# A change to a kernel

A Trainium2 kernel in Tile for eight cores. Each change is traced through the code before it is run; then its result is given, and at the end why.

## The inputs

From the reference program:

~~~python
kernel_name = 'mk_adaln_ffn_d1_seqx_r4_4d2ea3'
~~~

The reference program's inputs, by name, type and shape, before any split over the cores:

~~~text
x: bfloat16 [8, 256, 512]
cond_2048: bfloat16 [8, 512]
L0_cond_W_emb: bfloat16 [512, 1024]
L0_cond_b_emb: bfloat16 [1024]
L0_cond_g_norm: bfloat16 [512]
L0_cond_W_qkv: bfloat16 [512, 1536]
L0_cond_g_q: bfloat16 [32]
L0_cond_g_k: bfloat16 [32]
L0_cond_W_out: bfloat16 [512, 512]
L0_ffn_w1: bfloat16 [1408, 512]
L0_ffn_w2: bfloat16 [512, 1408]
L0_ffn_w3: bfloat16 [1408, 512]
~~~

## The kernel

This version passes the check below. Parts that the changes do not touch are left out, as marked.

~~~python
from contextlib import ExitStack
from concourse import mybir
from concourse.kernels.custom_comms.operand import get_peer_info
from concourse.libnrt import ArmIdentity
BF16 = mybir.dt.bfloat16
F16 = mybir.dt.float16
F32 = mybir.dt.float32
I32 = mybir.dt.int32
ALU = mybir.AluOpType
ACT = mybir.ActivationFunctionType
AX = mybir.AxisListType
ENG = mybir.EngineType
CORES = ("core_a", "core_b", "hbm")
GROUPS = [list(range(8))]
MAGIC = 1536.0
NW = 1408 * 512
SAFE_LOGIT = 70.0
CHUNKS = [(0, 0, 8, 44, 0), (1, 0, 8, 44, 352), (2, 0, 5, 88, 704), (2, 5, 3, 88, 1144)]
PIECES = [(0, slice(0, 256)), (0, slice(256, 512)), (1, slice(0, 256)), (1, slice(256, 512))]
def input_shard_spec():
    return {
        "x": (CORES, None, None),
        "cond_2048": (CORES, None),
        "L0_ffn_w1": (CORES, None),
        "L0_ffn_w2": (CORES, None),
        "L0_ffn_w3": (CORES, None),
    }
def kernel(tc, ins, outs):
# ... lines 29 to 31 left out
    wqkv_d, gq_d, gk_d, wout_d = ins["L0_cond_W_qkv"], ins["L0_cond_g_q"], ins["L0_cond_g_k"], ins["L0_cond_W_out"]
    w1_d, w2_d, w3_d = ins["L0_ffn_w1"], ins["L0_ffn_w2"], ins["L0_ffn_w3"]
    out = outs[0]
    logical_pa = {a.logical: a.pa for a in (ArmIdentity(k, n=128) for k in range(128))}
    with ExitStack() as stack, tc.sbuf_pool(name="c", bufs=1) as cp, \
# ... lines 37 to 41 left out
        cvec = cp.tile([4, 128], BF16, name="cvec")
        nc.scalar.dma_start(out=cvec[:], in_=cond_d[0].rearrange("(a b) -> a b", b=128))
        x_sb = cp.tile([128, 2, 512], BF16, name="x_sb")
        nc.sync.dma_start(out=x_sb[:], in_=x_d[0].rearrange("(t p) d -> p t d", p=128))
        gvec = cp.tile([12, 128], BF16, name="gvec")
        nc.scalar.dma_start(out=gvec[0:4, :], in_=gn_d[:].rearrange("(a b) -> a b", b=128))
        nc.scalar.dma_start(out=gvec[4:12, :], in_=bemb_d[:].rearrange("(a b) -> a b", b=128))
        wemb = cp.tile([128, 4, 1024], BF16, name="wemb")
# ... lines 50 to 52 left out
        wqkv = cp.tile([128, 4, 1536], BF16, name="wqkv")
        wq_r = wqkv_d[:, :].rearrange("(b p) c -> p b c", p=128)
        def load_qk(h):
            for c in range(2):
                cs = slice(c * 512 + h * 256, c * 512 + h * 256 + 256)
                nc.sync.dma_start(out=wqkv[:, :, cs], in_=wq_r[:, :, cs])
        w13s = cp.tile([88, 2, 2, 512], BF16, name="w13s")
        w2s = cp.tile([64, 1408], BF16, name="w2s")
        load_qk(0)
        nc.sync.dma_start(out=w13s[:, 0], in_=w1_d[:, :].rearrange("(i p) d -> p i d", p=88))
        nc.sync.dma_start(out=w13s[:, 1], in_=w3_d[:, :].rearrange("(i p) d -> p i d", p=88))
        load_qk(1)
        w2f = cp.tile([128, 704], BF16, name="w2f")
        nc.sync.dma_start(out=w2f[:], in_=w2_d[:, :].flatten().rearrange("(p f) -> p f", p=128))
        nc.sync.dma_start(out=wqkv[:, :, 1024:1536], in_=wq_r[:, :, 1024:1536])
        nc.sync.dma_start(out=w2s[:], in_=w2_d[:, :])
        wout = cp.tile([128, 4, 512], BF16, name="wout")
        nc.sync.dma_start(out=wout[:], in_=wout_d[:, :].rearrange("(b p) c -> p b c", p=128))
        warm = cp.tile([128, 512], BF16, name="warm")
        nc.vector.memset(warm[:], 0.0)
        onesb = cp.tile([128, 128], BF16, name="onesb")
        nc.vector.memset(onesb[:], 1.0)
        ident = cp.tile([128, 128], BF16, name="ident")
        nc.gpsimd.affine_select(out=ident[:], in_=onesb[:], pattern=[[-1, 128]], compare_op=ALU.is_equal,
                                fill=0.0, base=0, channel_multiplier=1)
        qvec = cp.tile([2, 4, 32], BF16, name="qvec")
        nc.gpsimd.dma_start(out=qvec[0:1], in_=gq_d[None, None, :].broadcast_to([1, 4, 32]))
        nc.gpsimd.dma_start(out=qvec[1:2], in_=gk_d[None, None, :].broadcast_to([1, 4, 32]))
        grow = cp.tile([1, 2, 32], BF16, name="grow")
        nc.gpsimd.dma_start(out=grow[:, 0, :], in_=gq_d[None, :])
        nc.gpsimd.dma_start(out=grow[:, 1, :], in_=gk_d[None, :])
        ones = cp.tile([128, 128], F32, name="ones")
        nc.vector.memset(ones[:], 1.0)
        eps6 = cp.tile([128, 1], F32, name="eps6")
        nc.vector.memset(eps6[:], 1e-6)
        magic = cp.tile([128, 1], F32, name="magic")
        nc.vector.memset(magic[:], MAGIC)
        nmagic = cp.tile([128, 1], F32, name="nmagic")
        nc.vector.memset(nmagic[:], -MAGIC)
        ident16 = cp.tile([128, 128], F16, name="ident16")
        nc.gpsimd.tensor_copy(out=ident16[:], in_=ident[:])
        ind = cp.tile([128, 28], BF16, name="ind")
        nc.vector.memset(ind[:], 0.0)
        e128 = cp.tile([128, 4, 32], BF16, name="e128")
        nc.vector.memset(e128[:], 1.0 / 32)
        e4 = cp.tile([128, 4], BF16, name="e4")
        nc.vector.memset(e4[:], 1.0 / 32)
        e5 = cp.tile([128, 4], BF16, name="e5")
        nc.gpsimd.affine_select(out=e5[:], in_=e4[:], pattern=[[-32, 4]], compare_op=ALU.is_ge,
                                fill=0.0, base=0, channel_multiplier=1)
        nc.gpsimd.affine_select(out=ind[:, 12:16], in_=e5[:], pattern=[[32, 4]], compare_op=ALU.is_ge,
                                fill=0.0, base=31, channel_multiplier=-1)
        e6 = cp.tile([128, 4, 32], BF16, name="e6")
        nc.gpsimd.affine_select(out=e6[:], in_=e128[:], pattern=[[-32, 4], [0, 32]], compare_op=ALU.is_ge,
                                fill=0.0, base=0, channel_multiplier=1)
        blk = cp.tile([128, 4, 32], BF16, name="blk")
        nc.gpsimd.affine_select(out=blk[:], in_=e6[:], pattern=[[32, 4], [0, 32]], compare_op=ALU.is_ge,
                                fill=0.0, base=31, channel_multiplier=-1)
        ones_big = cp.tile([16, 512], F16, name="ones_big")
        nc.vector.memset(ones_big[:], 1.0)
        bc = cp.tile([16, 4, 4, 32], F16, name="bc")
        nc.gpsimd.affine_select(out=bc[:].rearrange("p a b c -> p (a b) c"),
                                in_=ones_big[:].rearrange("p (a c) -> p a c", c=32),
                                pattern=[[-1, 16], [0, 32]],
                                compare_op=ALU.is_equal, fill=0.0, base=0, channel_multiplier=1)
        sums = cp.tile([128, 3], F32, name="sums")
        nc.vector.memset(sums[:], 0.0)
        v_sb = cp.tile([128, 2, 16, 33], BF16, name="v_sb")
        nc.gpsimd.memset(v_sb[:, :, :, 32:33], 1.0)
        nc.scalar.preload_act_table_set("natural_log_exp_and_others")
        def keep_warm(n, pool=None, tag="s"):
            w_ps = (pool or ps).tile([128, 512], F32, name="w_ps", tag=tag)
            for _ in range(n):
                nc.tensor.matmul(w_ps[:], lhsT=warm[:, 0:128], rhs=warm[:], start=True, stop=True)
        keep_warm(8)
        ssq = cp.tile([128, 2], F32, name="ssq")
        xr = cp.tile([128, 2, 512], BF16, name="xr")
        xrs = cp.tile([128, 2], F32, name="xrs")
        xln = cp.tile([128, 2], F32, name="xln")
        junk = wk.tile([128, 2, 512], BF16, name="junk", tag="junk")
# ... lines 133 to 137 left out
        c_ps = pt.tile([128, 4], BF16, name="c_ps", tag="t")
        nc.tensor.transpose(c_ps[:], cvec[:], ident[0:4, 0:4])
        keep_warm(1)
        cond_b = cp.tile([128, 4], BF16, name="cond_b")
        nc.vector.tensor_copy(out=cond_b[:], in_=c_ps[:])
        xT_ps = [pt.tile([128, 4, 128], BF16, name="xT_ps", tag="t") for _ in range(2)]
        xT = cp.tile([128, 4, 256], BF16, name="xT")
        xnT = cp.tile([128, 4, 256], BF16, name="xnT")
        ss_ps = [pq.tile([128, 4], F32, name="ss_ps", tag="q") for _ in range(2)]
        def matvec(i):
            for c in range(4):
                for b in range(4):
                    nc.tensor.matmul(ss_ps[i][:, c:c + 1],
                                     lhsT=wemb[:, b, i * 512 + c * 128:i * 512 + (c + 1) * 128],
                                     rhs=cond_b[:, b:b + 1], start=b == 0, stop=b == 3)
        def xflip(t):
            nc.vector.tensor_scalar(out=xr[:, t, :], in0=x_sb[:, t, :], scalar1=xrs[:, t:t + 1], scalar2=None,
                                    op0=ALU.mult)
            for b in range(4):
                nc.tensor.transpose(xT_ps[t][:, b, :], xr[:, t, b * 128:(b + 1) * 128], ident[:])
            if t == 0:
                nc.scalar.copy(out=xT[:, :, 0:128], in_=xT_ps[0][:])
# ... lines 160 to 166 left out
        g_ps = pt.tile([128, 12], BF16, name="g_ps", tag="t")
        nc.tensor.transpose(g_ps[:], gvec[:], ident[0:12, 0:12])
        gb = cp.tile([128, 12], F32, name="gb")
        nc.vector.tensor_copy(out=gb[:], in_=g_ps[:])
        ss = cp.tile([128, 8], F32, name="ss")
        nc.vector.tensor_tensor(out=ss[:, 0:4], in0=ss_ps[0][:], in1=gb[:, 4:8], op=ALU.add)
        nc.vector.tensor_tensor(out=ss[:, 4:8], in0=ss_ps[1][:], in1=gb[:, 8:12], op=ALU.add)
        a_sc = cp.tile([128, 4], F32, name="a_sc")
        nc.vector.scalar_tensor_tensor(out=a_sc[:], in0=ss[:, 0:4], scalar=1.0, in1=gb[:, 0:4],
                                       op0=ALU.add, op1=ALU.mult)
        q_ps = pt.tile([128, 2], BF16, name="q_ps", tag="t")
# ... lines 178 to 182 left out
        gq_b = cp.tile([128, 2], F32, name="gq_b")
        nc.vector.tensor_copy(out=gq_b[:], in_=q_ps[:])
        gqk = cp.tile([128, 1], F32, name="gqk")
        nc.vector.scalar_tensor_tensor(out=gqk[:], in0=gq_b[:, 0:1], scalar=32 ** -0.5, in1=gq_b[:, 1:2],
                                       op0=ALU.mult, op1=ALU.mult)
        gprod = cp.tile([1, 32], F32, name="gprod")
        gmax = cp.tile([1, 1], F32, name="gmax")
        flag = cp.tile([1, 1], I32, name="flag")
        def flag_of():
            nc.vector.tensor_tensor(out=gprod[:], in0=grow[:, 0, :], in1=grow[:, 1, :], op=ALU.mult)
            nc.vector.tensor_reduce(out=gmax[:], in_=gprod[:], axis=AX.X, op=ALU.max, apply_absolute_value=True)
            nc.vector.tensor_scalar(out=flag[:], in0=gmax[:], scalar1=32 ** 0.5, scalar2=SAFE_LOGIT, op0=ALU.mult,
                                    op1=ALU.is_gt)
        def abs_sum(eng, src, col):
            p, n = src.shape
            if eng is nc.scalar:
                junk2 = wk.tile([128, 1024], BF16, name="junk2", tag="junk2")
                nc.scalar.activation(out=junk2[0:p, 0:n], in_=src, func=ACT.Abs, accum_out=sums[0:p, col:col + 1])
            else:
                nc.vector.tensor_reduce(out=sums[0:p, col:col + 1], in_=src, axis=AX.X, op=ALU.add,
                                        apply_absolute_value=True)
        qk_ps, qk_sb, qkn_sb, rms, rstds, pTs, sq_sb, bc_pss = {}, {}, {}, {}, {}, {}, {}, {}
        o_tok = cp.tile([128, 2, 512], BF16, name="o_tok")
        oT = cp.tile([128, 4, 256], BF16, name="oT")
        def proj(g, h):
            if h == 0:
                if g < 2:
                    qk_ps[g] = pq.tile([128, 512], F32, name="qk_ps", tag="q")[:]
                else:
                    qk_ps[g] = pt.tile([128, 512], F32, name="qk_ps2", tag="t")[:]
            for b in range(4):
                nc.tensor.matmul(qk_ps[g][:, h * 256:(h + 1) * 256],
                                 lhsT=wqkv[:, b, h * 512 + g * 128:h * 512 + (g + 1) * 128],
                                 rhs=xnT[:, b, :], start=b == 0, stop=b == 3)
        def evac(g, eng):
            qk_sb[g] = cp.tile([128, 512], BF16, name=f"qk_sb{g}")
            if eng is nc.scalar:
                nc.scalar.copy(out=qk_sb[g][:], in_=qk_ps[g])
            else:
                nc.vector.tensor_copy(out=qk_sb[g][:], in_=qk_ps[g])
        def squares(g, eng):
            sq_sb[g] = wk.tile([128, 512], BF16, name="sq", tag="sq")
            eng.tensor_tensor(out=sq_sb[g][:], in0=qk_sb[g][:], in1=qk_sb[g][:], op=ALU.mult)
        def direct_squares(g):
            sq_sb[g] = wk.tile([128, 512], BF16, name="sq", tag="sq")
            nc.scalar.activation(out=sq_sb[g][:], in_=qk_ps[g], func=ACT.Square)
        def direct_ln(g):
            if g == 0:
                rstds["ms"] = ps.tile([128, 2, 512], F32, name="ms_ps", tag="s")
            ms_ps = rstds["ms"][:, g, :]
            nc.tensor.matmul(ms_ps, lhsT=blk[:].rearrange("p a b -> p (a b)"), rhs=sq_sb[g][:], start=True,
                             stop=True)
            rstds["ln", g] = wk.tile([128, 512], F32, name="dln", tag="dln")
            nc.scalar.activation(out=rstds["ln", g][:], in_=ms_ps, func=ACT.Ln, bias=eps6[:])
        def direct_exp(g):
            rstds["d", g] = wk.tile([128, 512], F32, name="drs", tag="drs")
            nc.scalar.activation(out=rstds["d", g][:], in_=rstds["ln", g][:], func=ACT.Exp, scale=-0.5)
        def sumsq(g):
            if g == 2:
                rms[1] = pt.tile([16, 256], F32, name="rms_ps", tag="t")
            for h in range(2):
                o = 12 - 4 * (2 * h + g % 2)
                nc.tensor.matmul(rms[1][:], lhsT=ind[:, o:o + 16], rhs=sq_sb[g][:, h * 256:(h + 1) * 256],
                                 start=(g == 2 and h == 0), stop=(g == 3 and h == 1))
        def rstd_of(half):
            rln = wk.tile([16, 256], F32, name="rln", tag="rln")
            nc.scalar.activation(out=rln[:], in_=rms[half][:], func=ACT.Ln, bias=eps6[0:16, :])
            rstd = cp.tile([16, 256], F16, name=f"rstd{half}")
            nc.scalar.activation(out=rstd[:], in_=rln[:], func=ACT.Exp, scale=-0.5)
            rstds[half] = rstd
        v_pss = {}
        def vproj(t, bs=(0, 1, 2, 3)):
            if bs[0] == 0:
                v_pss[t] = (pt if t else pq).tile([128, 512], F32, name="v_ps2", tag="t" if t else "q")
            for b in bs:
                nc.tensor.matmul(v_pss[t][:], lhsT=xnT[:, b, t * 128:(t + 1) * 128], rhs=wqkv[:, b, 1024:1536],
                                 start=b == 0, stop=b == 3)
        def vevac(t):
            nc.vector.tensor_copy(out=v_sb[:, t, :, 0:32], in_=v_pss[t][:].rearrange("p (h d) -> p h d", d=32))
        def spread(g):
            bc_ps = (pq if g == 2 else pt).tile([128, 512], F32, name="bc_ps", tag="q" if g == 2 else "t")
            bc_pss[g] = bc_ps
            for h in range(2):
                nc.tensor.matmul(bc_ps[:, h * 256:(h + 1) * 256],
                                 lhsT=bc[:, 2 * h + g % 2].rearrange("p a b -> p (a b)"), rhs=rstds[g // 2][:],
                                 start=True, stop=True)
        def qknorm(g):
            src, scl = (qk_ps[g], rstds["d", g]) if g < 2 else (qk_sb[g], bc_pss[g])
            qkn = cp.tile([128, 512], BF16, name=f"qkn{g}")
            qkn_sb[g] = qkn
            nc.vector.scalar_tensor_tensor(out=qkn[:, 0:256], in0=src[:, 0:256], scalar=gqk[:, 0:1],
                                           in1=scl[:, 0:256], op0=ALU.mult, op1=ALU.mult)
            nc.vector.tensor_tensor(out=qkn[:, 256:512], in0=src[:, 256:512], in1=scl[:, 256:512], op=ALU.mult)
        def scores(g, pr):
            qkn = qkn_sb[g]
            s_ps = ps.tile([128, 2, 2, 256], F32, name="s_ps", tag="s")
            for kt in range(2):
                for i in range(2):
                    r = 32 * (2 * pr + i)
                    nc.tensor.matmul(s_ps[:, i, kt, :], lhsT=qkn[r:r + 32, 256 + kt * 128:256 + (kt + 1) * 128],
                                     rhs=qkn[r:r + 32, 0:256], start=True, stop=True)
            pT = wk.tile([128, 2, 2, 256], BF16, name="pT", tag="pT", bufs=4)
            nc.scalar.activation(out=pT[:].rearrange("p i k q -> p (i k q)"),
                                 in_=s_ps[:].rearrange("p i k q -> p (i k q)"), func=ACT.Exp)
            for t in range(2):
                pTs["all", g, pr, t] = pT[:, :, :, t * 128:(t + 1) * 128]
            for i in range(2):
                for kt in range(2):
                    for t in range(2):
                        pTs[g, 2 * pr + i, kt, t] = pT[:, i, kt, t * 128:(t + 1) * 128]
        s2_pss = {}
        def scores2(pr, t):
            s_ps = ps.tile([128, 2, 2, 2, 128], F32, name="s_ps", tag="s")
            for gg in range(2):
                qkn = qkn_sb[2 + gg]
                for kt in range(2):
                    for i in range(2):
                        r = 32 * (2 * pr + i)
                        nc.tensor.matmul(s_ps[:, i, gg, kt, :],
                                         lhsT=qkn[r:r + 32, 256 + kt * 128:256 + (kt + 1) * 128],
                                         rhs=qkn[r:r + 32, t * 128:(t + 1) * 128], start=True, stop=True)
            s2_pss[pr, t] = s_ps
        def weigh2(pr, t):
            s_ps = s2_pss[pr, t]
            pT = wk.tile([128, 2, 2, 2, 128], BF16, name="pT2", tag="pT2", bufs=4)
            nc.scalar.activation(out=pT[:].rearrange("p i g k q -> p (i g k q)"),
                                 in_=s_ps[:].rearrange("p i g k q -> p (i g k q)"), func=ACT.Exp)
            for gg in range(2):
                pTs["all", 2 + gg, pr, t] = pT[:, :, gg]
            for i in range(2):
                for kt in range(2):
                    for gg in range(2):
                        pTs[2 + gg, 2 * pr + i, kt, t] = pT[:, i, gg, kt, :]
        o_pss, m_pss = {}, {}
        def pv(t, gs, pool, tag):
            if tag == "s":
                both = pool.tile([128, 2, 512], F32, name="o_ps", tag=tag)
                o_ps = both[:, 0, 0:264].rearrange("p (g j d) -> p g j d", g=2, d=33)
                m_pss[1] = both[:, 1, 0:8].rearrange("p (r f) -> p r f", f=1)
            else:
                o_ps = pool.tile([128, len(gs), 4, 33], F32, name="o_ps", tag=tag)[:]
            o_pss[t, gs] = o_ps
            for k, g in enumerate(gs):
                for j in range(4):
                    for kt in range(2):
                        nc.tensor.matmul(o_ps[:, k, j, 0:33], lhsT=pTs[g, j, kt, t], rhs=v_sb[:, kt, 4 * g + j, :],
                                         start=kt == 0, stop=kt == 1)
        rcs = {}
        def invert(t, gs):
            n = len(gs)
            rcs[t, gs] = wk.tile([128, n, 4, 1], F32, name=f"rc{n}", tag=f"rc{n}")
            nc.vector.reciprocal(out=rcs[t, gs][:], in_=o_pss[t, gs][:, :, :, 32:33])
        def normalise(t, gs):
            o_ps, n = o_pss[t, gs], len(gs)
            if (t, gs) not in rcs:
                invert(t, gs)
            rc = rcs[t, gs]
            nc.vector.tensor_tensor(
                out=o_tok[:, t, gs[0] * 128:(gs[-1] + 1) * 128].rearrange("p (j d) -> p j d", d=32),
                in0=o_ps[:, :, :, 0:32].rearrange("p g j d -> p (g j) d"),
                in1=rc[:].rearrange("p g j o -> p (g j) o").broadcast_to([128, 4 * n, 32]), op=ALU.mult)
        def flip(t, gs, eng=None):
            oT_ps = pt.tile([128, len(gs), 128], BF16, name="oT_ps", tag="t")
            for k, g in enumerate(gs):
                nc.tensor.transpose(oT_ps[:, k, :], o_tok[:, t, g * 128:(g + 1) * 128], ident[:])
            dst = oT[:, gs[0]:gs[-1] + 1, t * 128:(t + 1) * 128]
            if eng is nc.scalar:
                nc.scalar.copy(out=dst, in_=oT_ps[:])
            else:
                nc.vector.tensor_copy(out=dst, in_=oT_ps[:])
        def exp_below_max(t, g, pr, s_ps):
# ... lines 354 to 360 left out
            mx = wk.tile([128, 2, 128], BF16, name="mx", tag="mx")
            for i in range(2):
                nc.vector.tensor_reduce(out=mx[:, i], in_=sv[i].rearrange("p k q -> p q k"), axis=AX.X, op=ALU.max)
            mxT = wk.tile([128, 8, 32], BF16, name="mxT", tag="mxT")
            nc.vector.transpose(out=mxT[:].rearrange("p a b -> p (a b)"), in_=mx[:].rearrange("p a b -> p (a b)"))
            m4 = wk.tile([128, 8], BF16, name="m4", tag="m4")
            nc.vector.tensor_reduce(out=m4[:], in_=mxT[:], axis=AX.X, op=ALU.max)
            for h in (64, 32):
                up_half = wk.tile([64, 8], BF16, name="up_half", tag="up_half")
                nc.vector.tensor_copy(out=up_half[0:h, :], in_=m4[h:2 * h, :])
                nc.vector.tensor_tensor(out=m4[0:h, :], in0=m4[0:h, :], in1=up_half[0:h, :], op=ALU.max)
            mrep = wk.tile([128, 8, 32], BF16, name="mrep", tag="mrep")
            for b in range(4):
                nc.vector.tensor_copy(out=mrep[32 * b:32 * b + 32], in_=m4[0:32, :, None].broadcast_to([32, 8, 32]))
            mrow = wk.tile([128, 2, 1, 128], BF16, name="mrow", tag="mrow")
            nc.vector.transpose(out=mrow[:].rearrange("p i o q -> p (i o q)"),
                                in_=mrep[:].rearrange("p a b -> p (a b)"))
            low = wk.tile([128, 2, 2, 128], F32, name="low", tag="low")
# ... lines 379 to 382 left out
        def max_fallback(t):
            with tc.If(unsafe > 0, preferred_fallthrough_block=False):
                s_ps = [(pt if t else pq).tile([128, 256], F32, name="sm_ps", tag="t" if t else "q")[:]
                        for _ in range(2)]
                for g in range(4):
                    for pr in range(2):
                        exp_below_max(t, g, pr, s_ps)
        pay13 = [cp.tile([128, 2, 2, 4, 44], BF16, name="pay130"), cp.tile([128, 2, 4, 88], BF16, name="pay131")]
        pay2 = cp.tile([128, 11, 64], BF16, name="pay2")
        wall13 = [cp.tile([128, 8, 2, 4, n], BF16, name=f"wall13{i}") for i, n in enumerate((44, 44, 88))]
        wall2 = cp.tile([128, 8, 11, 64], BF16, name="wall2")
        mean = cp.tile([128, 4], F32, name="mean")
        nmean = cp.tile([128, 4], F32, name="nmean")
        rmean = cp.tile([128, 4], F32, name="rmean")
        every = [cp.tile([128, 8, n], F32, name=f"every{n}") for n in (2, 1)]
        wqs = {}
        def send_sums(i):
            src = sums[:, 0:2] if i == 0 else sums[:, 2:3]
            inc = cc.remote_dma_broadcast_einops(every[i][:], src, remote_sem=cc.sems[4 + i],
                                                 repeat="R p f -> S p R f")
            cc.wait_inc(cc.sems[4 + i], inc, acquire=[every[i][:]])
        def means_sum(i):
            if i == 0:
                m_pss[i] = pt.tile([128, 8, 2], F32, name="m_ps", tag="t")[:]
            nc.tensor.matmul(m_pss[i], lhsT=ones[:], rhs=every[i][:], start=True, stop=True)
        def means(i):
            cs = slice(0, 2) if i == 0 else slice(2, 3)
            if i == 0:
                means_sum(i)
            m_ps = m_pss[i]
            nc.vector.tensor_reduce(out=mean[:, cs], in_=m_ps.rearrange("p r f -> p f r"), axis=AX.X, op=ALU.add)
            nc.vector.tensor_scalar(out=mean[:, cs], in0=mean[:, cs], scalar1=1.0 / NW, scalar2=1e-5, op0=ALU.mult,
                                    op1=ALU.max)
            nc.vector.tensor_scalar(out=nmean[:, cs], in0=mean[:, cs], scalar1=-1.0, scalar2=None, op0=ALU.mult)
            nc.vector.reciprocal(out=rmean[:, cs], in_=mean[:, cs])
        wcls = {}
        def wclip13(i, w):
            if w == 0:
                wcls[i] = wk.tile([88, 2, 512], BF16, name="wcl", tag="wcl")
                wqs[i] = wk.tile([88, 2, 512], F16, name="wq", tag="wq")
            nc.vector.tensor_scalar(out=wcls[i][:, w], in0=w13s[:, w, i], scalar1=mean[0:88, w:w + 1],
                                    scalar2=nmean[0:88, w:w + 1], op0=ALU.min, op1=ALU.max)
        def wround13(i, w, eng):
            eng.tensor_scalar(out=wqs[i][:, w], in0=wcls[i][:, w], scalar1=rmean[0:88, w:w + 1],
                              scalar2=MAGIC, op0=ALU.mult, op1=ALU.add)
        wt_pss = {}
        def wflip13(i):
            wt_ps = wt_pss[i] = pt.tile([128, 2, 4, 88], F16, name="wt_ps", tag="t")
            for w in range(2):
                for b in range(4):
                    nc.tensor.transpose(wt_ps[:, w, b, :], wqs[i][:, w, b * 128:(b + 1) * 128], ident16[0:88, 0:88])
        def wevac13(i, eng):
            wt_ps = wt_pss[i]
            if i == 0:
                dst = pay13[0][:].rearrange("p q w b c -> p q (w b) c")
                src = wt_ps[:].rearrange("p w b (q c) -> p q (w b) c", q=2)
            else:
                dst, src = (z[:].rearrange("p w b c -> p (w b c)") for z in (pay13[1], wt_ps))
            if eng is nc.scalar:
                nc.scalar.activation(out=dst, in_=src, func=ACT.Identity, bias=nmagic[:])
            else:
                nc.vector.tensor_scalar(out=dst, in0=src, scalar1=MAGIC, scalar2=None, op0=ALU.subtract)
        def wquant2():
            wcl2 = cp.tile([64, 1408], BF16, name="wcl2")
            wq2 = cp.tile([64, 2, 8, 88], F16, name="wq2")
            nc.vector.tensor_scalar(out=wcl2[:], in0=w2s[:], scalar1=mean[0:64, 2:3], scalar2=nmean[0:64, 2:3],
                                    op0=ALU.min, op1=ALU.max)
            cl = wcl2[:].rearrange("p (r i c) -> p i r c", i=2, c=88)
            for dst, src in ((wq2[:, 0].rearrange("p r (a c) -> p (r a c)", c=44).rearrange(
                    "p (q r c) -> p q r c", q=2, c=44), cl[:, 0].rearrange("p r (q c) -> p q r c", c=44)),
                    (wq2[:, 1], cl[:, 1])):
                nc.gpsimd.tensor_scalar(out=dst, in0=src, scalar1=rmean[0:64, 2:3], scalar2=MAGIC, op0=ALU.mult,
                                        op1=ALU.add)
            wqs[2] = wq2
        def wflip2():
            wt_ps = pt.tile([128, 11, 64], F16, name="wt2_ps", tag="t")
            src = wqs[2][:].rearrange("p i r c -> p (i r c)")
            for j in range(11):
                nc.tensor.transpose(wt_ps[:, j, :], src[:, j * 128:(j + 1) * 128], ident16[0:64, 0:64])
            nc.scalar.activation(out=pay2[:].rearrange("p j c -> p (j c)"), in_=wt_ps[:].rearrange("p j c -> p (j c)"),
                                 func=ACT.Identity, bias=nmagic[:])
        walls = (*wall13, wall2)
        def send_weight(*ks):
            for k in ks:
                src = (pay13[0][:, 0], pay13[0][:, 1], pay13[1][:], pay2[:])[k]
                dst = walls[k]
                pat = "p r j c -> p r (j c)" if k == 3 else "p r w b c -> p r (w b c)"
                inc = cc.remote_dma_broadcast_einops(dst[:].rearrange(pat), src.rearrange(pat.replace(" r", "")),
                                                     remote_sem=cc.sems[k], repeat="R p f -> S p R f")
                cc.wait_inc(cc.sems[k], inc, acquire=[dst[:]])
        fins = [cp.tile([128, cs.stop - cs.start], BF16, name=f"fin{k}") for k, (_, cs) in enumerate(PIECES)]
        st = [dict(), dict()]
        def outproj(t, i, gs):
            tk = slice(t * 128, (t + 1) * 128)
            if gs[0] == 0:
                if t == 0 and i:
                    y_ps = ps.tile([128, 2, 512], F32, name="y_ps", tag="s")[:, 0, 0:256]
                else:
                    y_ps = pq.tile([128, 256], F32, name="y_ps", tag="q")[:]
                st[t]["y", i] = y_ps
            y_ps = st[t]["y", i]
            for g in gs:
                own = g // 2 == i
                res = y_ps[:, (g % 2) * 128:(g % 2 + 1) * 128]
                if own and g == 3:
                    nc.tensor.matmul(res, lhsT=oT[:, g, tk], rhs=ident[:], start=False, stop=False,
                                     skip_group_check=True)
                nc.tensor.matmul(y_ps, lhsT=oT[:, g, tk], rhs=wout[:, g, i * 256:(i + 1) * 256], start=g == 0,
                                 stop=g == 3)
                if own and g < 3:
                    nc.tensor.matmul(res, lhsT=oT[:, g, tk], rhs=ident[:], start=False, stop=False,
                                     skip_group_check=True)
        def yquant(t):
            y_ps = [st[t]["y", i] for i in range(2)]
            am = wk.tile([128, 2], F32, name="am", tag="am")
            nc.vector.tensor_reduce(out=am[:, 0:1], in_=y_ps[0], axis=AX.X, op=ALU.max, apply_absolute_value=True)
            top = wk.tile([128, 1], F32, name="top", tag="top")
            nc.vector.tensor_scalar(out=top[:], in0=am[:, 0:1], scalar1=1e-5, scalar2=None, op0=ALU.max)
            nc.vector.tensor_reduce(out=am[:, 1:2], in_=y_ps[1], axis=AX.X, op=ALU.max, apply_absolute_value=True)
            dq = wk.tile([128, 1], F32, name="dq", tag="dq")
            nc.vector.tensor_scalar(out=dq[:], in0=am[:, 1:2], scalar1=top[:], scalar2=1.0 / 127, op0=ALU.max,
                                    op1=ALU.mult)
            sc = wk.tile([128, 1], F32, name="sc", tag="sc")
            nc.vector.reciprocal(out=sc[:], in_=dq[:])
            yq = [wk.tile([128, 256], F16, name=f"yq{i}", tag=f"yq{i}") for i in range(2)]
# ... lines 508 to 510 left out
            c13 = wk.tile([128, 2], F32, name="c13", tag="c13")
            nc.vector.tensor_scalar(out=c13[:], in0=mean[:, 0:2], scalar1=dq[:], scalar2=None, op0=ALU.mult)
            st[t].update(c13=c13, yq=yq)
        def floor_of(t):
            c13 = st[t]["c13"]
            floor = wk.tile([128, 2], F32, name="floor", tag="floor")
            nc.vector.reciprocal(out=floor[:, 0:1], in_=c13[:, 1:2])
            nc.vector.tensor_scalar(out=floor[:, 1:2], in0=floor[:, 0:1], scalar1=1e-5 / 127, scalar2=None,
                                    op0=ALU.mult)
            st[t].update(floor=floor)
        def yflip(t):
            yq = st[t]["yq"]
            xq = [wk.tile([128, 2, 128], BF16, name=f"xq{i}", tag=f"xq{i}") for i in range(2)]
            yT_ps = pt.tile([128, 4, 128], F16, name="yT_ps", tag="t")
            for b in range(4):
                nc.tensor.transpose(yT_ps[:, b, :], yq[b // 2][:, (b % 2) * 128:(b % 2 + 1) * 128], ident16[:])
            st[t]["yT"] = yT_ps
            st[t]["xq"] = xq
        def yevac(t):
            xq = st[t]["xq"]
            for i in range(2):
                nc.vector.tensor_scalar(out=xq[i][:], in0=st[t]["yT"][:, 2 * i:2 * i + 2, :], scalar1=MAGIC,
                                        scalar2=127.0, op0=ALU.subtract, op1=ALU.min)
            hh = wk.tile([128, 1409], F32, name="hh", tag="hh")
            hm = wk.tile([128, 4], F32, name="hm", tag="hm")
            st[t].update(hh=hh, hm=hm)
        def up(t, c):
            s = st[t]
            xq = s["xq"]
            k, r0, nr, width, _ = CHUNKS[c]
            h_ps = ps.tile([128, 2, 512], F32, name="h_ps", tag="s")
            for w in range(2):
                for b in range(4):
                    nc.tensor.matmul(h_ps[:, w, 0:nr * width].rearrange("p (r c) -> p r c", r=nr), lhsT=xq[b // 2][:, b % 2, :],
                                     rhs=wall13[k][:, r0:r0 + nr, w, b, :], start=b == 0, stop=b == 3)
            s["h", c] = h_ps
        def up_post(t, c):
            s = st[t]
            c13, hh, hm, h_ps = s["c13"], s["hh"], s["hm"], s["h", c]
            _, _, nr, width, lo = CHUNKS[c]
            n = nr * width
            sg = wk.tile([128, 440], F32, name="sg", tag="sg")
            nc.scalar.activation(out=sg[:, 0:n], in_=h_ps[:, 0, 0:n], func=ACT.Silu, scale=c13[:, 0:1])
            nc.vector.tensor_tensor(out=hh[:, lo:lo + n], in0=h_ps[:, 1, 0:n], in1=sg[:, 0:n], op=ALU.mult)
        def up_max(t, c):
            hh, hm = st[t]["hh"], st[t]["hm"]
            _, _, nr, width, lo = CHUNKS[c]
            n = nr * width
            last = c == 3
            nc.vector.tensor_reduce(out=hm[:, c:c + 1], in_=hh[:, lo:lo + n + last], axis=AX.X, op=ALU.max,
                                    apply_absolute_value=True)
            if c == 2:
                nc.vector.tensor_reduce(out=hh[:, 1408:1409], in_=hm[:, 0:3], axis=AX.X, op=ALU.max)
        def hscale(t):
            s = st[t]
            hd = wk.tile([128, 1], F32, name="hd", tag="hd")
            nc.vector.tensor_scalar(out=hd[:], in0=s["hm"][:, 3:4], scalar1=1.0 / 127, scalar2=s["floor"][:, 1:2],
                                    op0=ALU.mult, op1=ALU.max)
            hf = wk.tile([128, 1], F32, name="hf", tag="hf")
            nc.vector.reciprocal(out=hf[:], in_=hd[:])
            hq = wk.tile([128, 1408], F16, name="hq", tag="hq")
            hT = wk.tile([128, 11, 128], BF16, name="hT", tag="hT")
            s.update(hd=hd, hf=hf, hq=hq, hT=hT)
        def hround(t, eng, lo, hi):
            hq, hh, hf = st[t]["hq"], st[t]["hh"], st[t]["hf"]
            if eng is nc.scalar:
                nc.scalar.activation(out=hq[:, lo:hi], in_=hh[:, lo:hi], func=ACT.Identity, scale=hf[:],
                                     bias=magic[:])
            else:
                nc.vector.tensor_scalar(out=hq[:, lo:hi], in0=hh[:, lo:hi], scalar1=hf[:], scalar2=MAGIC,
                                        op0=ALU.mult, op1=ALU.add)
        def outscale(t):
            ho = wk.tile([128, 1], F32, name="ho", tag="ho")
            nc.vector.tensor_scalar(out=ho[:], in0=st[t]["hd"][:], scalar1=st[t]["c13"][:, 1:2],
                                    scalar2=mean[:, 2:3], op0=ALU.mult, op1=ALU.mult)
            st[t]["ho"] = ho
        def hflip(t, lo, hi, pool=None, tag="t"):
            hq, hT = st[t]["hq"], st[t]["hT"]
            hT_ps = (pool or pt).tile([128, 4, 128], F16, name="hT_ps", tag=tag)
            for j in range(lo, hi):
                nc.tensor.transpose(hT_ps[:, j - lo, :], hq[:, j * 128:(j + 1) * 128], ident16[:])
            nc.vector.tensor_scalar(out=hT[:, lo:hi, :], in0=hT_ps[:, 0:hi - lo, :], scalar1=MAGIC,
                                    scalar2=127.0, op0=ALU.subtract, op1=ALU.min)
        def down(t, lo, hi, cs=slice(0, 512)):
            if lo == 0:
                st[t]["o2", cs.start] = pq.tile([128, 512], F32, name="o2_ps", tag="q")
            rs = slice(cs.start // 64, cs.stop // 64)
            for j in range(lo, hi):
                nc.tensor.matmul(st[t]["o2", cs.start][:, cs].rearrange("p (r c) -> p r c", c=64),
                                 lhsT=st[t]["hT"][:, j, :], rhs=wall2[:, rs, j, :], start=j == 0, stop=j == 10)
        def finish(k, off_dve=False):
            t, cs = PIECES[k]
            if off_dve:
                od = wk.tile([128, 256], F32, name="od", tag="od")
                nc.scalar.activation(out=od[:], in_=st[t]["o2", cs.start][:, cs], func=ACT.Identity,
                                     scale=st[t]["ho"][:])
                nc.gpsimd.tensor_tensor(out=fins[k][:], in0=od[:], in1=x_sb[:, t, cs], op=ALU.add)
                return
            nc.vector.scalar_tensor_tensor(out=fins[k][:], in0=st[t]["o2", cs.start][:, cs], scalar=st[t]["ho"][:],
                                           in1=x_sb[:, t, cs], op0=ALU.mult, op1=ALU.add)
        cc = stack.enter_context(tc.collective(
            replica_groups=GROUPS, shared_outs=[w[:] for w in (*walls, *every)], sems=6))
        proj(0, 0)
        proj(0, 1)
        direct_squares(0)
        proj(1, 0)
        direct_ln(0)
        proj(1, 1)
        abs_sum(nc.vector, w13s[:, 0].rearrange("p i d -> p (i d)"), 0)
        abs_sum(nc.vector, w13s[:, 1].rearrange("p i d -> p (i d)"), 1)
        send_sums(0)
        direct_squares(1)
        direct_exp(0)
        proj(2, 0)
        proj(2, 1)
        evac(2, nc.vector)
        direct_ln(1)
        direct_exp(1)
        qknorm(0)
        proj(3, 0)
        proj(3, 1)
        direct_squares(3)
        scores(0, 0)
        squares(2, nc.vector)
        evac(3, nc.vector)
        vproj(0, (0, 1))
        sumsq(2)
        sumsq(3)
        rstd_of(1)
        scores(0, 1)
        qknorm(1)
        flag_of()
        abs_sum(nc.vector, w2f[:], 2)
        send_sums(1)
        vproj(0, (2, 3))
        means(0)
        scores(1, 0)
        spread(2)
        spread(3)
        qknorm(2)
        qknorm(3)
        vproj(1, (0, 1))
        scores(1, 1)
        vproj(1, (2, 3))
        keep_warm(1, pq, "q")
        vevac(0)
        scores2(0, 0)
        weigh2(0, 0)
        vevac(1)
# ... lines 660 to 662 left out
        scores2(1, 0)
        weigh2(1, 0)
        keep_warm(2, pq, "q")
        scores2(0, 1)
        keep_warm(1, pq, "q")
# ... lines 668 to 670 left out
        weigh2(0, 1)
        pv(0, (0, 1), pt, "t")
        pv(0, (2, 3), pq, "q")
        wflip13(0)
        wevac13(0, nc.scalar)
        send_weight(0, 1)
        scores2(1, 1)
        weigh2(1, 1)
# ... lines 679 to 681 left out
        wclip13(1, 0)
        wround13(1, 0, nc.gpsimd)
        flip(0, (0, 1))
        wclip13(1, 1)
        wround13(1, 1, nc.gpsimd)
        flip(0, (2, 3))
        outproj(0, 0, (0, 1))
# ... lines 689 to 692 left out
        wflip13(1)
        pv(1, (0, 1), pq, "q")
        pv(1, (2, 3), ps, "s")
        yquant(0)
# ... lines 697 to 766 left out
        gats = [cp.tile([128, 8, cs.stop - cs.start], BF16, name=f"gat{k}") for k, (_, cs) in enumerate(PIECES)]
# ... lines 768 to 787 left out
~~~

## The check

Each version is built for the chip and then run in the instruction-level simulator with its race detector on. The run must end, and the outputs must be finite and agree with the reference within bounds. A version can fail by a data race, a semaphore race, a deadlock, NaN or inf, wrong values, a read of memory that it has not written, or a refusal by the build. The simulator fills memory that was never written with NaN and refuses most reads of bytes that still belong to an earlier tile. Tile gives a tile its slot at its first write; tiles of one tag take their slots in the order in which the code first writes them, while other ready work may be reordered; a deadlock over slots is found when the kernel is built.

## Change 1, to the kernel above

~~~diff
--- before.py
+++ after.py
@@ -62,12 +62,13 @@
         nc.sync.dma_start(out=w13s[:, 0], in_=w1_d[:, :].rearrange("(i p) d -> p i d", p=88))
         nc.sync.dma_start(out=w13s[:, 1], in_=w3_d[:, :].rearrange("(i p) d -> p i d", p=88))
         load_qk(1)
+        nc.sync.dma_start(out=wqkv[:, :, 1024:1536], in_=wq_r[:, :, 1024:1536])
         w2f = cp.tile([128, 704], BF16, name="w2f")
-        nc.sync.dma_start(out=w2f[:], in_=w2_d[:, :].flatten().rearrange("(p f) -> p f", p=128))
-        nc.sync.dma_start(out=wqkv[:, :, 1024:1536], in_=wq_r[:, :, 1024:1536])
-        nc.sync.dma_start(out=w2s[:], in_=w2_d[:, :])
         wout = cp.tile([128, 4, 512], BF16, name="wout")
-        nc.sync.dma_start(out=wout[:], in_=wout_d[:, :].rearrange("(b p) c -> p b c", p=128))
+        def late_loads():
+            nc.scalar.dma_start(out=w2f[:], in_=w2_d[:, :].flatten().rearrange("(p f) -> p f", p=128))
+            nc.scalar.dma_start(out=w2s[:], in_=w2_d[:, :])
+            nc.scalar.dma_start(out=wout[:], in_=wout_d[:, :].rearrange("(b p) c -> p b c", p=128))
         warm = cp.tile([128, 512], BF16, name="warm")
         nc.vector.memset(warm[:], 0.0)
         onesb = cp.tile([128, 128], BF16, name="onesb")
@@ -93,20 +94,12 @@
         nc.gpsimd.tensor_copy(out=ident16[:], in_=ident[:])
         ind = cp.tile([128, 28], BF16, name="ind")
         nc.vector.memset(ind[:], 0.0)
-        e128 = cp.tile([128, 4, 32], BF16, name="e128")
-        nc.vector.memset(e128[:], 1.0 / 32)
         e4 = cp.tile([128, 4], BF16, name="e4")
         nc.vector.memset(e4[:], 1.0 / 32)
         e5 = cp.tile([128, 4], BF16, name="e5")
         nc.gpsimd.affine_select(out=e5[:], in_=e4[:], pattern=[[-32, 4]], compare_op=ALU.is_ge,
                                 fill=0.0, base=0, channel_multiplier=1)
         nc.gpsimd.affine_select(out=ind[:, 12:16], in_=e5[:], pattern=[[32, 4]], compare_op=ALU.is_ge,
-                                fill=0.0, base=31, channel_multiplier=-1)
-        e6 = cp.tile([128, 4, 32], BF16, name="e6")
-        nc.gpsimd.affine_select(out=e6[:], in_=e128[:], pattern=[[-32, 4], [0, 32]], compare_op=ALU.is_ge,
-                                fill=0.0, base=0, channel_multiplier=1)
-        blk = cp.tile([128, 4, 32], BF16, name="blk")
-        nc.gpsimd.affine_select(out=blk[:], in_=e6[:], pattern=[[32, 4], [0, 32]], compare_op=ALU.is_ge,
                                 fill=0.0, base=31, channel_multiplier=-1)
         ones_big = cp.tile([16, 512], F16, name="ones_big")
         nc.vector.memset(ones_big[:], 1.0)
@@ -199,8 +192,8 @@
                 junk2 = wk.tile([128, 1024], BF16, name="junk2", tag="junk2")
                 nc.scalar.activation(out=junk2[0:p, 0:n], in_=src, func=ACT.Abs, accum_out=sums[0:p, col:col + 1])
             else:
-                nc.vector.tensor_reduce(out=sums[0:p, col:col + 1], in_=src, axis=AX.X, op=ALU.add,
-                                        apply_absolute_value=True)
+                eng.tensor_reduce(out=sums[0:p, col:col + 1], in_=src, axis=AX.X, op=ALU.add,
+                                  apply_absolute_value=True)
         qk_ps, qk_sb, qkn_sb, rms, rstds, pTs, sq_sb, bc_pss = {}, {}, {}, {}, {}, {}, {}, {}
         o_tok = cp.tile([128, 2, 512], BF16, name="o_tok")
         oT = cp.tile([128, 4, 256], BF16, name="oT")
@@ -220,99 +213,66 @@
                 nc.scalar.copy(out=qk_sb[g][:], in_=qk_ps[g])
             else:
                 nc.vector.tensor_copy(out=qk_sb[g][:], in_=qk_ps[g])
-        def squares(g, eng):
-            sq_sb[g] = wk.tile([128, 512], BF16, name="sq", tag="sq")
-            eng.tensor_tensor(out=sq_sb[g][:], in0=qk_sb[g][:], in1=qk_sb[g][:], op=ALU.mult)
-        def direct_squares(g):
-            sq_sb[g] = wk.tile([128, 512], BF16, name="sq", tag="sq")
+        def squares(g):
+            sq_sb[g] = wk.tile([128, 512], BF16, name="sq", tag="sq", bufs=4)
             nc.scalar.activation(out=sq_sb[g][:], in_=qk_ps[g], func=ACT.Square)
-        def direct_ln(g):
+        def sumsq(g):
             if g == 0:
-                rstds["ms"] = ps.tile([128, 2, 512], F32, name="ms_ps", tag="s")
-            ms_ps = rstds["ms"][:, g, :]
-            nc.tensor.matmul(ms_ps, lhsT=blk[:].rearrange("p a b -> p (a b)"), rhs=sq_sb[g][:], start=True,
-                             stop=True)
-            rstds["ln", g] = wk.tile([128, 512], F32, name="dln", tag="dln")
-            nc.scalar.activation(out=rstds["ln", g][:], in_=ms_ps, func=ACT.Ln, bias=eps6[:])
-        def direct_exp(g):
-            rstds["d", g] = wk.tile([128, 512], F32, name="drs", tag="drs")
-            nc.scalar.activation(out=rstds["d", g][:], in_=rstds["ln", g][:], func=ACT.Exp, scale=-0.5)
-        def sumsq(g):
-            if g == 2:
-                rms[1] = pt.tile([16, 256], F32, name="rms_ps", tag="t")
+                both = ps.tile([128, 2, 512], F32, name="rms_ps", tag="s")
+                rms[0], rms[1] = both[0:16, 0, 0:256], both[0:16, 1, 0:256]
             for h in range(2):
                 o = 12 - 4 * (2 * h + g % 2)
-                nc.tensor.matmul(rms[1][:], lhsT=ind[:, o:o + 16], rhs=sq_sb[g][:, h * 256:(h + 1) * 256],
-                                 start=(g == 2 and h == 0), stop=(g == 3 and h == 1))
+                nc.tensor.matmul(rms[g // 2], lhsT=ind[:, o:o + 16], rhs=sq_sb[g][:, h * 256:(h + 1) * 256],
+                                 start=(g % 2 == 0 and h == 0), stop=(g % 2 == 1 and h == 1))
         def rstd_of(half):
             rln = wk.tile([16, 256], F32, name="rln", tag="rln")
-            nc.scalar.activation(out=rln[:], in_=rms[half][:], func=ACT.Ln, bias=eps6[0:16, :])
+            nc.scalar.activation(out=rln[:], in_=rms[half], func=ACT.Ln, bias=eps6[0:16, :])
             rstd = cp.tile([16, 256], F16, name=f"rstd{half}")
             nc.scalar.activation(out=rstd[:], in_=rln[:], func=ACT.Exp, scale=-0.5)
             rstds[half] = rstd
         v_pss = {}
         def vproj(t, bs=(0, 1, 2, 3)):
             if bs[0] == 0:
-                v_pss[t] = (pt if t else pq).tile([128, 512], F32, name="v_ps2", tag="t" if t else "q")
+                v_pss[t] = pt.tile([128, 512], F32, name="v_ps2", tag="t")
             for b in bs:
                 nc.tensor.matmul(v_pss[t][:], lhsT=xnT[:, b, t * 128:(t + 1) * 128], rhs=wqkv[:, b, 1024:1536],
                                  start=b == 0, stop=b == 3)
         def vevac(t):
             nc.vector.tensor_copy(out=v_sb[:, t, :, 0:32], in_=v_pss[t][:].rearrange("p (h d) -> p h d", d=32))
         def spread(g):
-            bc_ps = (pq if g == 2 else pt).tile([128, 512], F32, name="bc_ps", tag="q" if g == 2 else "t")
+            bc_ps = pq.tile([128, 512], F32, name="bc_ps", tag="q")
             bc_pss[g] = bc_ps
             for h in range(2):
                 nc.tensor.matmul(bc_ps[:, h * 256:(h + 1) * 256],
                                  lhsT=bc[:, 2 * h + g % 2].rearrange("p a b -> p (a b)"), rhs=rstds[g // 2][:],
                                  start=True, stop=True)
         def qknorm(g):
-            src, scl = (qk_ps[g], rstds["d", g]) if g < 2 else (qk_sb[g], bc_pss[g])
+            src, scl = qk_sb[g], bc_pss[g]
             qkn = cp.tile([128, 512], BF16, name=f"qkn{g}")
             qkn_sb[g] = qkn
             nc.vector.scalar_tensor_tensor(out=qkn[:, 0:256], in0=src[:, 0:256], scalar=gqk[:, 0:1],
                                            in1=scl[:, 0:256], op0=ALU.mult, op1=ALU.mult)
             nc.vector.tensor_tensor(out=qkn[:, 256:512], in0=src[:, 256:512], in1=scl[:, 256:512], op=ALU.mult)
-        def scores(g, pr):
+        s_pss = {}
+        def scores(g, t):
             qkn = qkn_sb[g]
-            s_ps = ps.tile([128, 2, 2, 256], F32, name="s_ps", tag="s")
+            s_ps = s_pss[g, t] = ps.tile([128, 2, 2, 2, 128], F32, name="s_ps", tag="s")
             for kt in range(2):
-                for i in range(2):
-                    r = 32 * (2 * pr + i)
-                    nc.tensor.matmul(s_ps[:, i, kt, :], lhsT=qkn[r:r + 32, 256 + kt * 128:256 + (kt + 1) * 128],
-                                     rhs=qkn[r:r + 32, 0:256], start=True, stop=True)
-            pT = wk.tile([128, 2, 2, 256], BF16, name="pT", tag="pT", bufs=4)
-            nc.scalar.activation(out=pT[:].rearrange("p i k q -> p (i k q)"),
-                                 in_=s_ps[:].rearrange("p i k q -> p (i k q)"), func=ACT.Exp)
-            for t in range(2):
-                pTs["all", g, pr, t] = pT[:, :, :, t * 128:(t + 1) * 128]
-            for i in range(2):
-                for kt in range(2):
-                    for t in range(2):
-                        pTs[g, 2 * pr + i, kt, t] = pT[:, i, kt, t * 128:(t + 1) * 128]
-        s2_pss = {}
-        def scores2(pr, t):
-            s_ps = ps.tile([128, 2, 2, 2, 128], F32, name="s_ps", tag="s")
-            for gg in range(2):
-                qkn = qkn_sb[2 + gg]
-                for kt in range(2):
+                for pr in range(2):
                     for i in range(2):
                         r = 32 * (2 * pr + i)
-                        nc.tensor.matmul(s_ps[:, i, gg, kt, :],
+                        nc.tensor.matmul(s_ps[:, i, pr, kt, :],
                                          lhsT=qkn[r:r + 32, 256 + kt * 128:256 + (kt + 1) * 128],
                                          rhs=qkn[r:r + 32, t * 128:(t + 1) * 128], start=True, stop=True)
-            s2_pss[pr, t] = s_ps
-        def weigh2(pr, t):
-            s_ps = s2_pss[pr, t]
-            pT = wk.tile([128, 2, 2, 2, 128], BF16, name="pT2", tag="pT2", bufs=4)
-            nc.scalar.activation(out=pT[:].rearrange("p i g k q -> p (i g k q)"),
-                                 in_=s_ps[:].rearrange("p i g k q -> p (i g k q)"), func=ACT.Exp)
-            for gg in range(2):
-                pTs["all", 2 + gg, pr, t] = pT[:, :, gg]
-            for i in range(2):
-                for kt in range(2):
-                    for gg in range(2):
-                        pTs[2 + gg, 2 * pr + i, kt, t] = pT[:, i, gg, kt, :]
+        def weigh(g, t):
+            pT = wk.tile([128, 2, 2, 2, 128], BF16, name="pT", tag="pT", bufs=8)
+            nc.scalar.activation(out=pT[:].rearrange("p i a k q -> p (i a k q)"),
+                                 in_=s_pss[g, t][:].rearrange("p i a k q -> p (i a k q)"), func=ACT.Exp)
+            for pr in range(2):
+                pTs["all", g, pr, t] = pT[:, :, pr]
+                for i in range(2):
+                    for kt in range(2):
+                        pTs[g, 2 * pr + i, kt, t] = pT[:, i, pr, kt, :]
         o_pss, m_pss = {}, {}
         def pv(t, gs, pool, tag):
             if tag == "s":
@@ -612,70 +572,73 @@
             replica_groups=GROUPS, shared_outs=[w[:] for w in (*walls, *every)], sems=6))
         proj(0, 0)
         proj(0, 1)
-        direct_squares(0)
-        proj(1, 0)
-        direct_ln(0)
-        proj(1, 1)
-        abs_sum(nc.vector, w13s[:, 0].rearrange("p i d -> p (i d)"), 0)
+        abs_sum(nc.scalar, w13s[:, 0].rearrange("p i d -> p (i d)"), 0)
         abs_sum(nc.vector, w13s[:, 1].rearrange("p i d -> p (i d)"), 1)
         send_sums(0)
-        direct_squares(1)
-        direct_exp(0)
+        squares(0)
+        late_loads()
+        proj(1, 0)
+        proj(1, 1)
+        evac(0, nc.vector)
+        sumsq(0)
+        squares(1)
+        evac(1, nc.vector)
         proj(2, 0)
+        sumsq(1)
+        rstd_of(0)
         proj(2, 1)
+        squares(2)
         evac(2, nc.vector)
-        direct_ln(1)
-        direct_exp(1)
-        qknorm(0)
         proj(3, 0)
         proj(3, 1)
-        direct_squares(3)
-        scores(0, 0)
-        squares(2, nc.vector)
-        evac(3, nc.vector)
+        squares(3)
+        spread(0)
+        flag_of()
+        qknorm(0)
+        spread(1)
         vproj(0, (0, 1))
         sumsq(2)
         sumsq(3)
         rstd_of(1)
-        scores(0, 1)
+        scores(0, 0)
+        weigh(0, 0)
         qknorm(1)
-        flag_of()
+        evac(3, nc.vector)
+        vproj(0, (2, 3))
+        spread(2)
+        scores(1, 0)
+        weigh(1, 0)
+        qknorm(2)
+        spread(3)
+        qknorm(3)
         abs_sum(nc.vector, w2f[:], 2)
         send_sums(1)
-        vproj(0, (2, 3))
+        vproj(1, (0, 1))
+        scores(2, 0)
+        weigh(2, 0)
+        vproj(1, (2, 3))
+        vevac(0)
+        scores(3, 0)
+        weigh(3, 0)
+        vevac(1)
         means(0)
-        scores(1, 0)
-        spread(2)
-        spread(3)
-        qknorm(2)
-        qknorm(3)
-        vproj(1, (0, 1))
-        scores(1, 1)
-        vproj(1, (2, 3))
-        keep_warm(1, pq, "q")
-        vevac(0)
-        scores2(0, 0)
-        weigh2(0, 0)
-        vevac(1)
         for w in range(2):
             wclip13(0, w)
             wround13(0, w, nc.vector)
-        scores2(1, 0)
-        weigh2(1, 0)
-        keep_warm(2, pq, "q")
-        scores2(0, 1)
-        keep_warm(1, pq, "q")
+        scores(0, 1)
         unsafe = nc.values_load_multi_w_load_instructions(
             flag[0:1, 0:1], engines=[ENG.PE, ENG.Activation, ENG.DVE], min_val=0, max_val=1)[1][0]
         max_fallback(0)
-        weigh2(0, 1)
+        weigh(0, 1)
         pv(0, (0, 1), pt, "t")
         pv(0, (2, 3), pq, "q")
+        scores(1, 1)
+        weigh(1, 1)
         wflip13(0)
         wevac13(0, nc.scalar)
         send_weight(0, 1)
-        scores2(1, 1)
-        weigh2(1, 1)
+        scores(2, 1)
+        weigh(2, 1)
         invert(0, (0, 1))
         normalise(0, (0, 1))
         normalise(0, (2, 3))
@@ -685,6 +648,8 @@
         wclip13(1, 1)
         wround13(1, 1, nc.gpsimd)
         flip(0, (2, 3))
+        scores(3, 1)
+        weigh(3, 1)
         outproj(0, 0, (0, 1))
         outproj(0, 1, (0, 1))
         outproj(0, 0, (2, 3))
~~~

### Trace

1. The hunks in order.
 - Loads: the V block of `wqkv` moves up on `nc.sync`; `w2f`, `w2s` and `wout` move into `late_loads()` on `nc.scalar`.
 - Constants: `e128`, `e6` and `blk` go.
 - `abs_sum`: the second branch calls `eng.tensor_reduce`.
 - Helpers: the `direct_*` functions go; `squares` becomes a ScalarE Square of `qk_ps[g]`, tag "sq" with `bufs=4`; `sumsq` takes one "s" tile with `rms[0]` and `rms[1]` in its halves; `vproj` uses "t" twice; `spread` uses "q" always; `qknorm` reads `qk_sb` and `bc_pss`.
 - `scores(g, t)` and `weigh(g, t)` replace `scores(g, pr)`, `scores2` and `weigh2`; "pT" gets `bufs=8`.
 - Schedule: calls are reordered and three `keep_warm` calls go.

2. Late loads: who writes the bytes before the first read? `late_loads()` is called after `squares(0)`. The first printed read of `w2f` is `abs_sum(nc.vector, w2f[:], 2)`, far later in the text. `wout` is first read in `outproj`, and `w2s` in `wquant2`, whose call is not printed. The writes carry the same tile names, so Tile puts semaphores between write and read. SP and ACT both issue hardware-generated DMAs, so plain copies are legal there. Closed.

3. `abs_sum(nc.scalar, ...)`: `p, n` is 88, 1024. `junk2[0:88, 0:1024]` fits its [128, 1024] tile. ScalarE writes `sums[0:88, 0:1]`, VectorE writes `sums[0:88, 1:2]`, and the earlier memset covers rows 88 to 127. `send_sums(0)` follows both. Operands are in SBUF, and the accumulator is F32. Closed.

4. `sumsq`: do the two accumulation groups clear each other? `both` is [128, 2, 512] F32, 2 KiB per half, so `rms[0]` and `rms[1]` lie in different banks. Group 0 runs g=0 h=0 with `o=12` (start), h=1 with `o=4`, g=1 h=0 with `o=8`, h=1 with `o=0` (stop). The nonzero columns 12:16 of `ind` land on output rows 0-3, 8-11, 4-7 and 12-15. `spread` selects `bc[:, 2 * h + g % 2]`, meaning the same rows. Group 1 repeats this in the other bank. The numbers agree.

5. Is every name alive before use? `evac(0)` and `evac(1)` come before `qknorm(0)` and `qknorm(1)`. `rstd_of(0)` precedes `spread(0)`; `rstd_of(1)` precedes `spread(2)`; `evac(2)` and `evac(3)` precede `qknorm(2)` and `qknorm(3)`. `qknorm` has one PSUM input, `bc_pss`, beside a bf16 SBUF one, which VectorE accepts. No printed line left after the change reads `blk`.

6. Slot order, with the pool depths left out and two slots assumed per tag.
 - Tag "q": `qk_ps[0]`, `qk_ps[1]`, then `spread(0)` after `squares(0)` and `evac(0)`, `spread(1)` after `evac(1)`, `spread(2)` after `qknorm(0)`, `spread(3)` after `qknorm(1)`.
 - Tag "t": `qk_ps[2]`, `qk_ps[3]`, `v_pss[0]` after `evac(2)`, `v_pss[1]` after `evac(3)`, `m_ps` after `vevac(0)`, `pv(0, (0, 1))` after `vevac(1)`.
 - Tag "s": the `rms` tile, `scores(0, 0)`, `scores(1, 0)` after `rstd_of(1)`, `scores(2, 0)` after `weigh(0, 0)`; later ones follow the weigh two back.
 Each release is written before its taker, so no cycle shows at that depth.

7. Views in `weigh`: `pT` is [i, pr, k, q]. `pT[:, :, pr]` has shape [128, 2, 2, 128], the shape the old `"all"` entries had. `pTs[g, 2 * pr + i, kt, t] = pT[:, i, pr, kt, :]` matches the matmul output index. Eight tiles are made and eight buffers exist; 8 × 2 KiB equals the former 4 + 4. These views leave attention unchanged.

8. `scores(g, t)`: which banks and which row tiles? The tile is [128, 2, 2, 2, 128] F32. One value of `i` spans 2·2·128·4 = 2048 bytes, exactly one bank. The line `r = 32 * (2 * pr + i)` sets the operands' start partition, hence the row tile of the array.
 First trips, kt=0:
 - pr=0, i=0: rows 0-31, bank 0, columns 0-127.
 - pr=0, i=1: rows 32-63, bank 1.
 - pr=1, i=0: rows 64-95, bank 0, columns 256-383.
 - pr=1, i=1: rows 96-127, bank 1.
 The last trip, kt=1 pr=1 i=1, is rows 96-127 into bank 1 again. Bank 0 thus receives row tiles 0 and 64, and bank 1 receives 32 and 96, with M=128 covering all four quadrants.

9. Did the earlier code do that? In old `scores(g, pr)`, `s_ps[:, i, kt, :]` had pr fixed, so bank i saw only row tile `32 * (2 * pr + i)`. In `scores2(pr, t)`, `s_ps[:, i, gg, kt, :]` also had pr fixed. Each bank had one row tile per tile lifetime. The change moves pr inside and breaks that.

10. Does anything order the rows-0 write against the rows-64 write? Both are TensorE matmuls with no semaphore between them. The Trainium skill's TensorE page says matmuls in distinct row groups run concurrently, starts about 4 ns apart, although they complete in program order. One matmul on rows 32 stands between, also in another row group, so it does not separate them. 128 columns stream for 53 ns or more, so the third starts while the first is writing. The PSUM page of the Trainium skill says different row tiles may not access one bank at once, that software must synchronise them, and that such writes raise a collision or give wrong sums. Tile gives two TensorE instructions queue order only, which does not cover different row tiles. Disjoint columns do not help, since the conflict is per bank and quadrant. The suspicion stands.

11. Remaining places. `spread` uses 16 rows at partition 0, one row tile. `proj`, `vproj` and `pv` contract over 128 rows. `max_fallback(0)` still comes after all four t=0 weighs; the body of `exp_below_max` is partly left out and is not judged.

12. Weighing: names, values, slots and operands hold in the printed lines. The fault in steps 8-10 is in every `scores` call, from `scores(0, 0)` on, whatever the schedule: matmuls of row tiles 0 and 64 (and 32 and 96) write one bank with nothing ordering them. The forecast is a PSUM bank conflict reported by the race detector, before any output comparison.

Verdict before the run: it fails with a data race (chance of passing: 5 in 100).

### Result

The version failed with a data race.

~~~text
concourse.bass_interp.WorkerRaceCondition: Worker process crashed during simulation: 1 (exit code 1), 2 (exit code 1), 3 (exit code 1), 4 (exit code 1), 5 (exit code 1), 6 (exit code 1), 7 (exit code 1), 8 (exit code 1)
Worker 1 raised bass_rust.PsumBankConflict: PSUM bank conflict (core 0): PE WRITE(s_ps_385) and the earlier PE WRITE(s_ps_385) both use PSUM bank 2, partitions 0-31, and nothing orders them: the earlier instruction is PE instruction #206 and engine PE is only synchronized with PE instructions through #188. PSUM collision: two Tensor Engine matmuls from different row tiles (stationary operands at SBUF partitions 0 and 64, tiling mode 32x128) write the same PSUM bank quadrant (partitions 0-127 and 0-127) without ordering. The PE array runs different row tiles of one tiling mode concurrently; on  [cut]
Prior Instruction I-386 :  PE Matmult out=[dt.float32@s_ps_385_set:[[1024, 128], [1, 128]]] in=[dt.bfloat16@qkn0_368_set:[[512, 32], [1, 128]], dt.bfloat16@qkn0_368_set+256:[[512, 32], [1, 128]]] start_tensor_calc=True stop_tensor_calc=True tile_size=(32, 128) tile_position=(0, 0) ldweights=False  layer=timed_kernel
Current Instruction I-388 :  PE Matmult out=[dt.float32@s_ps_385_set+256:[[1024, 128], [1, 128]]] in=[dt.bfloat16@qkn0_368_set+32768:[[512, 32], [1, 128]], dt.bfloat16@qkn0_368_set+33024:[[512, 32], [1, 128]]] start_tensor_calc=True stop_tensor_calc=True tile_size=(32, 128) tile_position=(64, 0) ldweights=False  layer=timed_kernel
Prior Instruction Traceback:
File "kernel.py", line 603, in kernel
scores(0, 0)
File "kernel.py", line 264, in scores
nc.tensor.matmul(s_ps[:, i, pr, kt, :],
~~~

## Trying a fix

Steps 8 to 10 found it: I-386 (`tile_position=(0, 0)`) is pr=0, i=0 of `scores(0, 0)`; I-388 (`(64, 0)`, output `+256`) is pr=1, i=0. PE instruction #206 is unordered beyond #188. Each bank needs one row tile, so each tile must fix pr.

~~~diff
--- before.py
+++ after.py
@@ -255,23 +255,26 @@
             nc.vector.tensor_tensor(out=qkn[:, 256:512], in0=src[:, 256:512], in1=scl[:, 256:512], op=ALU.mult)
         s_pss = {}
-        def scores(g, t):
-            qkn = qkn_sb[g]
-            s_ps = s_pss[g, t] = ps.tile([128, 2, 2, 2, 128], F32, name="s_ps", tag="s")
-            for kt in range(2):
-                for pr in range(2):
+        def scores(u, t):
+            half, pr = divmod(u, 2)
+            s_ps = s_pss[u, t] = ps.tile([128, 2, 2, 2, 128], F32, name="s_ps", tag="s")
+            for gg in range(2):
+                qkn = qkn_sb[2 * half + gg]
+                for kt in range(2):
                     for i in range(2):
                         r = 32 * (2 * pr + i)
-                        nc.tensor.matmul(s_ps[:, i, pr, kt, :],
+                        nc.tensor.matmul(s_ps[:, i, gg, kt, :],
                                          lhsT=qkn[r:r + 32, 256 + kt * 128:256 + (kt + 1) * 128],
                                          rhs=qkn[r:r + 32, t * 128:(t + 1) * 128], start=True, stop=True)
-        def weigh(g, t):
+        def weigh(u, t):
+            half, pr = divmod(u, 2)
             pT = wk.tile([128, 2, 2, 2, 128], BF16, name="pT", tag="pT", bufs=8)
             nc.scalar.activation(out=pT[:].rearrange("p i a k q -> p (i a k q)"),
-                                 in_=s_pss[g, t][:].rearrange("p i a k q -> p (i a k q)"), func=ACT.Exp)
-            for pr in range(2):
-                pTs["all", g, pr, t] = pT[:, :, pr]
+                                 in_=s_pss[u, t][:].rearrange("p i a k q -> p (i a k q)"), func=ACT.Exp)
+            for gg in range(2):
+                g = 2 * half + gg
+                pTs["all", g, pr, t] = pT[:, :, gg]
                 for i in range(2):
                     for kt in range(2):
-                        pTs[g, 2 * pr + i, kt, t] = pT[:, i, pr, kt, :]
+                        pTs[g, 2 * pr + i, kt, t] = pT[:, i, gg, kt, :]
         o_pss, m_pss = {}, {}
         def pv(t, gs, pool, tag):
@@ -601,7 +604,7 @@
         sumsq(3)
         rstd_of(1)
+        qknorm(1)
         scores(0, 0)
         weigh(0, 0)
-        qknorm(1)
         evac(3, nc.vector)
         vproj(0, (2, 3))
~~~

Each score tile now holds one pr of two head groups, so bank i receives only row tile `32 * (2 * pr + i)`. A later tile waits for the exponential's read. The first call now needs `qkn_sb[1]`, hence the move behind `qknorm(1)`. Tile counts and sizes stay: eight "pT" tiles in eight buffers, and four units per t still precede `max_fallback(0)`. The remaining risk is a second fault in the new schedule or in left-out lines. Chance of passing: 84 in 100.

The patched version passed the check.

The pass confirms that one `pr` per tile removes the reported conflict; the patched version was not run on a chip. The patch cures the fault. It gives up the one-group score tiles: `scores(0, 0)` now waits for `qknorm(1)`. "must fix pr" is too strong: a wait between the row tiles would also order them. "#206 is unordered beyond #188" misreads the message: PE is synchronized with PE instructions only through #188, so nothing orders the earlier instruction #206 before the current one. "four units per t still precede `max_fallback(0)`" holds for t=0 alone. The `qknorm(1)` move was not tested alone.

## Why change 1 failed

The deciding rule stands in the PSUM page of the Trainium skill: different row tiles may not write one bank and quadrant together, disjoint columns included, and queue order is not enough. Before the change, `pr` was fixed for each score tile, so each bank met one row tile, and the exponential's read stood before its next use. That page measured such collisions on trn2 as error 1004 at 4 or more fp32 columns per matmul; these write 128, so a chip run would likely end in that error.

The trace in hindsight. Steps 8 to 10 decided it: the bank span, the row tile per `pr`, and the missing order. Step 6 rested on an assumed two slots per tag, since the pool lines are left out. The patched version keeps the order of the "s" and "q" tiles and passed, so no slot deadlock was hidden there, though the assumed depth itself stays unconfirmed. The failing run settles neither the values of steps 4 and 7 nor the loads of step 2; the patched version carries the same `sumsq` and loads and passed, while its `weigh` views differ from those of step 7. Rows 32 against 96 in the other bank are not named by the message; the patch removes that pair too.

To carry over. When a change repacks which matmuls share one PSUM tile, list for each bank the start partitions of the stationary operands; writes of two different row tiles of one tiling mode into one bank and quadrant need a wait or an explicit drain between them, even on disjoint columns.
